# A change to a kernel

A Trainium2 kernel in raw Bass. Each change is traced through the code before it is run; then its result is given, and at the end why.

## The inputs

From the reference program:

~~~python
kernel_name = 'mk_vit_tower_cls_d1_tok_img4096_r4_da1356'
~~~

The reference program's inputs, by name, type and shape:

~~~text
x: float32 [64, 128, 64, 2]
cls_tok: float32 [1, 1, 1024]
L0_tok_log_dt: float32 [128]
L0_tok_B: float32 [128, 64, 2]
L0_tok_inv_A_real: float32 [128, 64]
L0_tok_A_imag: float32 [128, 64]
L0_attn_Lambda_ri: float32 [64, 2]
L0_attn_p_ri: float32 [64, 2]
L0_attn_q_ri: float32 [64, 2]
L0_attn_Vc_ri: float32 [64, 64, 2]
L0_attn_Ct_ri: float32 [1, 64, 2]
L0_attn_Bp: float32 [64, 1]
L0_attn_D: float32 [1]
L0_attn_log_step: float32 [1]
L0_ffn_W_base: float32 [1024, 1024]
L0_ffn_b_base: float32 [1024]
L0_ffn_W_router: float32 [8, 1024]
L0_ffn_b_router: float32 [8]
L0_ffn_lora_A: float32 [8, 1024, 16]
L0_ffn_lora_B: float32 [8, 16, 1024]
~~~

## The kernel

This version passes the check below. Parts that the changes do not touch are left out, as marked.

~~~python
from contextlib import ExitStack
import numpy as np
import concourse.bass as bass
from concourse import mybir
F32 = mybir.dt.float32
F32R = mybir.dt.float32r
I32 = mybir.dt.int32
U16 = mybir.dt.uint16
ALU = mybir.AluOpType
ACT = mybir.ActivationFunctionType
AX = mybir.AxisListType
P = 128
C = 64
H = 128
N = 64
L = 1024
NB = L // P
E = 8
RK = 16
ER = E * RK
AR = ER + E
WA = AR + L
CUTS = (0, 386, 774, WA)
NC = len(CUTS) - 1
TH = P // C
TILES = H // TH
NE, NF = 8, 16
PW = NB + NE + NF
EPS = 1e-5
MAGIC = 12582912.0
MAGIC13 = 1536.0
TWO_PI = float(np.float32(6.2831850))
# ... lines 33 to 41 left out
def shape_tables():
    f = np.float32
    ident = np.eye(P, dtype=f)
    power = np.concatenate([128 * np.arange(NB), 16 * np.arange(NE), np.arange(NF)])
    phase = np.zeros((P, PW))
    phase[0::2, 0:NB + NE] = 0.25
    powers = np.concatenate([np.broadcast_to(power, (P, PW)), phase], 1).astype(f)
    half = np.pi * np.arange(L) / L
    half = np.stack([np.cos(half), np.sin(half)]).astype(f)
# ... lines 51 to 53 left out
    twiddle = np.concatenate([np.cos(ang), -np.sin(ang)], 2) / L
    k = np.arange(1, E + 1)
    mean_of_top = np.tril(np.ones((E, E))) / k[:, None]
    sparse = np.concatenate([mean_of_top.ravel(), -1.0 / k])
    mask = np.triu(np.ones((P, P)))
# ... lines 59 to 65 stand in the diff
        "k_half": np.concatenate([half[0], half[1]], 1),
        "k_small": small.astype(f),
        "k_sparse": sparse.astype(f),
    }
def laid_out(a):
    def paired(m):
        return np.repeat(m, 2, axis=0)
    def halves(m):
        return np.tile(m.reshape(N, -1), (2, 1))
    def rows(v):
# ... lines 76 to 99 left out
def raw(t, offset, dims):
    return bass.AP(tensor=t.tensor, offset=offset, ap=[list(d) for d in dims])
def build(nc, a, out, dbg=None):
    with ExitStack() as ctx:
        def sb(name, shape, dt=F32):
            return ctx.enter_context(nc.sbuf_tensor(name, shape, dt))
# ... lines 106 to 109 left out
        with nc.sbuf_tensor("early", [P, 7, L], F32) as early:
            pass
        g_hi, g_lo = sb("g_hi", [P, TH, NB, C], F32R), sb("g_lo", [P, TH, NB, C], F32R)
        h1_lo = sb("h1_lo", [P, NB, P], F32R)
        h2_hi, h2_lo = sb("h2_hi", [P, 2, NB, P], F32R), sb("h2_lo", [P, 2, NB, P], F32R)
# ... lines 115 to 121 stand in the diff
        t_hi, t_lo = sb("t_hi", [P, L], F32R), sb("t_lo", [P, L], F32R)
        t_sum_hi, t_sum_lo = sb("t_sum_hi", [P, 5 * P], F32R), sb("t_sum_lo", [P, 5 * P], F32R)
        t_first = sb("t_first", [P, P])
        neg_cum = sb("neg_cum", [P, L])
        biases = sb("biases", [P, L + 2 * E + E * E])
        bias, b_router, sparse = biases[:, 0:L], biases[:, L:L + E], biases[:, L + E:]
        planes_t = sb("planes_t", [P, 7, P])
        cls_hi, cls_lo = sb("cls_hi", [P, NB], F32R), sb("cls_lo", [P, NB], F32R)
# ... lines 130 to 137 stand in the diff
        q_a, q_b = sb("q_a", [P, TH, P]), sb("q_b", [P, TH, P])
        q_hi, q_lo = sb("q_hi", [P, TH, P], F32R), sb("q_lo", [P, TH, P], F32R)
        h1_t = sb("h1_t", [P, NB, P])
        h1_hi = sb("h1_hi", [P, NB, P], F32R)
        h1, h2 = sb("h1", [P, L]), sb("h2", [P, L])
# ... lines 143 to 153 left out
        top_sums = sb("top_sums", [P, E, E])
        tau1 = sb("tau1", [P, 1])
# ... lines 156 to 162 stand in the diff
        p_b = psum("p_b", 1024)
        p_f = psum("p_f", NC * 512)
        names = ("ld_first ld_second ld_third ld_half ld_small ld_const ld_clst ld_cls ld_ar ld_lora ld_bias ld_x0 ld_x1 "
# ... lines 166 to 172 stand in the diff
                 "h1T h1_t h1hi h1lo h1cut h1go h1turn h1_sb mvar1 rs1 y_mm u_out u_added h2_s h2cut h2go h2turn h2_t h2hi h2lo mvar2 rs2 h2b "
                 "ar_mm base0 gated hwT hw_split u_done u_hi_s u_split o_mm fin").split()
        S = {n: sem(n) for n in names}
# ... lines 176 to 185 left out
        def pieces(space, widths):
            at, found = 0, []
# ... lines 188 to 191 left out
        LH = L // 2
# ... lines 193 to 209 left out
        ar_raw = ar_flat.rearrange("p (k n) -> p k n", k=NB)
# ... lines 211 to 219 left out
        inv_re, inv_im = h1[:, 0:LH], h2[:, 0:LH]
        t_rev = h2[:, :]
        w_raw = (h2_bias[:, 0, :], h2_bias[:, 1, :], res[:, 0, :], res[:, 1, :]) + tuple(early[:, i, :] for i in (3, 5, 4, 6))
        u = q_b[:, :, :].rearrange("p h b -> p (h b)")
        u_hi, u_lo = t_hi[:, 6 * P:8 * P], t_lo[:, 6 * P:8 * P]
# ... lines 225 to 232 stand in the diff
            return words.bitcast(U16).rearrange("p (l r) -> p r l", r=2)
        def by_head_psum(bank):
            return bank[:, :].rearrange("p (h a c) -> p h a c", h=TH, a=NB)
# ... lines 236 to 242 left out
        def bcast(ap, axis, count):
            shape = list(ap.shape)
            shape.insert(axis, count)
            return ap.unsqueeze(axis).broadcast_to(shape)
# ... lines 247 to 254 left out
        def step_chain(eng, name):
            count = [0]
            def own(ins):
                count[0] += 1
                ins.then_inc(S[name], 1)
            def start():
                count[0] = 0
                eng.sem_clear(S[name])
            own.start, own.wait = start, lambda: eng.wait_ge(S[name], count[0])
            return own
        mul, add, sub = ALU.mult, ALU.add, ALU.subtract
# ... lines 266 to 295 left out
        def _(sp):
            def load(dst, src, s):
                sp.dma_start(dst, src).then_inc(S[s], 16)
# ... lines 299 to 309 left out
            load(ident4[:, :], a["k_ident"], "ld_const")
            load(ar_flat, a["low_rank"], "ld_ar")
# ... lines 312 to 318 stand in the diff
                load(x_in[:, t % 2, :], x_tiles[:, t - 1, :], f"ld_x{t % 2}")
            load(lora_b, a["lora_b"], "ld_lora")
            for i in range(6, 8):
                load_w(i)
            load(biases[:, 0:L + E + E * E + E], raw(a["biases"], 0, [[0, P], [1, L + E + E * E + E]]), "ld_bias")
            sp.wait_ge(S["s4_sum"], 1)
            load(h1[:, :], raw(a["cls"], 0, [[0, P], [1, L]]), "ld_cls")
            sp.wait_ge(S["s4_ktc"], 1)
            sp.dma_start(raw(kpad, P, [[P, NB], [1, P]]), k_rows).then_inc(S["k_out"], 16)
            sp.wait_ge(S["k_out"], 32)
            sp.dma_start(t_rev, raw(kpad, 1, [[1, P], [1, L]])).then_inc(S["k_back"], 16)
            def load_x(t, par):
                load(x_in[:, par, :], x_tiles[:, bass.ds(t - 1, 1), :].rearrange("p t f -> p (t f)"), f"ld_x{par}")
            def store(t, par):
                for k in range(TH):
                    dst = out[:, bass.ds(TH * t + k - 1, 1), :].rearrange("c a l -> c (a l)")
                    sp.dma_start(dst, res[k * C:(k + 1) * C, par, :]).then_inc(S[f"stored{par}"], 16)
            def turn_h1(t):
                sp.wait_ge(S["h1cut"], t)
                sp.sem_inc(S["h1go"], 1)
                sp.dma_start_transpose(h1_turned[:, :, :], h1_halves[:, :, :].rearrange("p r l -> p (r l)"))\
                    .then_inc(S["h1turn"], 16)
            def turn_h2(t):
                sp.wait_ge(S["h2cut"], t)
                sp.sem_inc(S["h2go"], 1)
                sp.dma_start_transpose(h2_turned[:, :, :], h2_halves).then_inc(S["h2turn"], 16)
            sp.wait_ge(S["x_ps"], 1)
            load_x(3, 1)
            sp.wait_ge(S["x_ps"], 2)
            load_x(4, 0)
            turn_h1(1)
            sp.wait_ge(S["x_ps"], 3)
# ... lines 351 to 355 left out
            def turn(t, par, more):
                if more:
                    sp.wait_ge(S["x_ps"], t + 3)
# ... lines 359 to 363 left out
                sp.wait_ge(S["fin"], NC * t + NC)
# ... lines 365 to 370 left out
            sp.wait_ge(S["stored0"], 16 + 32 * (TILES // 2))
            sp.wait_ge(S["stored1"], 32 * (TILES // 2))
# ... lines 373 to 376 left out
        def sum_of_kernel(pe):
            for bank in range(2):
                cols = slice(512 * bank, 512 * bank + 512)
                last = pe.matmul(p_b[:, cols], ones[:, :], cum_blocks[:, cols], start=True, stop=True)
            last.then_inc(S["cum_mm"], 1)
        def sums_of_blocks(pe):
            for cols in (slice(0, 4 * P), slice(4 * P, 5 * P)):
                pe.matmul(p_b[:, cols], exch, t_rev[:, P + cols.start:P + cols.stop], start=True, stop=False)
                last = pe.matmul(p_b[:, cols], exch, t_rev[:, 3 * P + cols.start:3 * P + cols.stop], start=False, stop=True)
            last.then_inc(S["t_sum_s"], 1)
        def triangle(pe, bank, start, stop):
            hi = 4 * bank + 4
            for j in range(4 * bank, hi - 1):
                three(pe, p_a[:, j * P:hi * P], h1_hi[:, j, :], h1_lo[:, j, :], t_hi[:, 0:(hi - j) * P], t_lo[:, 0:(hi - j) * P],
                      start and j == 4 * bank, False)
            return pe.matmul(p_a[:, (hi - 1) * P:hi * P], h1_t[:, hi - 1, :], t_first[:, :], start=False, stop=stop)
# ... lines 393 to 400 stand in the diff
                pe.wait_ge(S["w_cent"], i + 1)
                if i in W_BEFORE:
                    pe.wait_ge(S["w_hi_s"], W_BEFORE[i] + 1)
                    pe.wait_ge(S["w_lo_s"], W_BEFORE[i] + 1)
                for k in range(NB):
                    last = pe.transpose(w_turned[i][:, k * P:(k + 1) * P], w_raw[i][:, k * P:(k + 1) * P], ident)
                last.then_inc(S["w_tr"], 1)
            pe.wait_ge(S["ld_const"], 16)
            turn_w(0)
            pe.wait_ge(S["p_chain"], 1)
            pe.wait_ge(S["ld_ar"], 16)
            for k in range(NB):
                last = pe.matmul(p_s[:, 256:256 + AR], ones[:, :], ar_raw[:, k, :], start=(k == 0), stop=(k == NB - 1))
            last.then_inc(S["ar_mean"], 1)
            turn_w(1)
# ... lines 416 to 429 stand in the diff
            pe.matmul(p_s[:, 64:80], dft_cos, at3[:, NB:3 * NB], start=True, stop=False)
            pe.matmul(p_s[:, 64:80], dft_sin, at3[:, 0:2 * NB], start=False, stop=True).then_inc(S["s4_b"], 1)
            pe.wait_ge(S["s4_k"], 1)
            pe.transpose(p_s[0:NB, 128:256], kern, ident).then_inc(S["s4_kt"], 1)
            turn_w(3)
            pe.wait_ge(S["w_hi_s"], 2)
            pe.wait_ge(S["w_lo_s"], 2)
            pe.wait_ge(S["k_back"], 16)
            pe.matmul(p_f[:, 0:512], exch, t_rev[:, 0:512], start=True, stop=True)
            pe.matmul(p_f[:, 512:6 * P], exch, t_rev[:, 512:6 * P], start=True, stop=True).then_inc(S["t_rev"], 1)
            pe.wait_ge(S["cum_blk"], 1)
            pe.wait_ge(S["w_hi_s"], 3)
            pe.wait_ge(S["w_lo_s"], 3)
# ... lines 443 to 446 left out
            pe.wait_ge(S["w_hi_s"], 4)
            pe.wait_ge(S["w_lo_s"], 4)
            def step(t, par, turn):
                n = t if isinstance(t, int) else None
                cur, feed, nxt = n is None or n <= TILES, n is None or n >= 1, n is None or n < TILES
                prv = 1 - par
                if cur:
                    pe.wait_ge(S["h1hi"], t + 1)
                    pe.wait_ge(S["h1lo"], t + 1)
                    if feed:
                        pe.wait_ge(S["h2_s"], 2 * t)
                    if n == 1:
# ... lines 459 to 471 stand in the diff
                    for i in range(2):
                        for x, out_block, at in ((2 + i, 4, 1 - i), (i, 6, 3 - i)):
                            last = three(pe, p_a[:, out_block * P:(out_block + 2) * P], h1_hi[:, x, :], h1_lo[:, x, :],
# ... lines 475 to 488 stand in the diff
                    pe.wait_ge(S["h2lo"], t)
                    feed_forward(t, prv, 0, n)
                if nxt:
# ... lines 492 to 494 left out
                    for h in range(TH):
                        g_of = [g[:, h, :, :].rearrange("p a c -> p (a c)") for g in (g_hi, g_lo)]
# ... lines 497 to 507 stand in the diff
                    pe.wait_ge(S["hw_split"], 2 * t)
                    if n == 1:
                        pe.wait_ge(S["lb_done"], 1)
                    for c in range(NC):
                        bank, w = product(c)
                        at = c * 512 + (AR if c == 0 else 0)
# ... lines 514 to 518 left out
            def feed_forward(t, prv, c, n):
                if n is None or n >= 2:
                    pe.wait_ge(S["fin"], NC * (t - 2) + c + 1)
                bank, w = product(c)
                for k in range(NB):
# ... lines 524 to 528 left out
                    last = three(pe, p_f[:, bank], h2_hi[:, prv, k, :], h2_lo[:, prv, k, :], wa_hi[:, k, w], wa_lo[:, k, w],
                                 k == 0, c == 0 and k == NB - 1)
                if c == 0:
                    last.then_inc(S["ar_mm"], 1)
            steps(pe, step)
        @block.scalar
        def _(act):
            def mean_w(i):
# ... lines 537 to 539 left out
                act.activation(neg_cum[:, :], w_raw[i], ACT.Copy, scale=-1.0 / L, accum_out=w_mean[:, i:i + 1]).then_inc(S["w_mean"], 1)
# ... lines 541 to 543 left out
            def high_w(i):
# ... lines 545 to 555 stand in the diff
            act.wait_ge(S["ld_clst"], 16)
            act.activation(cls_hi[:, :], cls_columns, ACT.Copy).then_inc(S["cls_s"], 1)
            act.activation(h1_t[:, :, :], bcast(cls_columns, 2, P), ACT.Copy).then_inc(S["h1_t"], 1)
            act.wait_ge(S["cls_s"], 2)
            act.activation(h1_hi[:, :, :], bcast(cls_hi[:, :].bitcast(F32), 2, P), ACT.Copy).then_inc(S["h1hi"], 1)
            act.activation(h1_lo[:, :, :], bcast(cls_lo[:, :].bitcast(F32), 2, P), ACT.Copy).then_inc(S["h1lo"], 1)
# ... lines 562 to 564 left out
            act.wait_ge(S["s4_re"], 1)
            act.activation(s4_cos, inv_re, ACT.Square).then_inc(S["s4_sq"], 1)
            act.wait_ge(S["s4_d"], 1)
            act.activation(s4_sin, inv_im, ACT.Square).then_inc(S["s4_sq"], 1)
# ... lines 569 to 571 left out
            act.activation(sin_om, phase, ACT.Sin).then_inc(S["ssm_s"], 1)
            act.activation(sin_half, phase, ACT.Sin, scale=0.5).then_inc(S["ssm_s"], 1)
# ... lines 574 to 577 left out
            act.activation(size_flat[:, 0:FIRST_HEADS * PW], size_flat[:, 0:FIRST_HEADS * PW], ACT.Exp).then_inc(S["size_done"], 1)
# ... lines 579 to 588 left out
            act.wait_ge(S["p_chain"], 3)
            act.activation(gate[:, 0:1], minus_half[:, :], ACT.Sin)
            def high_q(t):
                act.wait_ge(S["q_done"], t)
                act.activation(q_hi[:, :, :], q_a[:, :, :], ACT.Copy).then_inc(S["q_hi_s"], 1)
            def x_to_psum(t, par, turn):
                act.wait_ge(S[f"ld_x{par}"], 16 * (turn + 1))
                act.activation(x_psum, x_in[:, par, :], ACT.Copy).then_inc(S["x_ps"], 1)
            def high_g(t):
                act.wait_ge(S["g_done"], t)
                act.activation(flat(g_hi), flat(g_a), ACT.Copy).then_inc(S["g_hi_s"], 1)
            def high_h1(t):
                act.wait_ge(S["h1_t"], t + 1)
                act.activation(h1_hi[:, :, :], h1_t[:, :, :], ACT.Copy).then_inc(S["h1hi"], 1)
            def take_h1(t, bank):
                act.wait_ge(S["h1T"], t)
                act.activation(by_head(h1_t), by_head_psum(bank), ACT.Copy).then_inc(S["h1_t"], 1)
                high_h1(t)
            def part_h1(t):
                act.activation(h1_halves[:, :, :], halves_of(flat_t(h1_t)), ACT.Copy).then_inc(S["h1cut"], 1)
            act.wait_ge(S["cum_in"], 1)
            for r in range(NB):
                last = act.activation(cum_blocks[:, r * P:(r + 1) * P], mask, ACT.Identity, scale=kern[:, r:r + 1],
                                      bias=prefix[:, r:r + 1])
            last.then_inc(S["cum_blk"], 1)
            high_w(3)
# ... lines 615 to 655 stand in the diff
                if cur and feed:
                    act.wait_ge(S["h2_s"], 2 * t + 2)
                    act.wait_ge(S["h2lo"], t)
                    act.activation(h2_halves.rearrange("p (r l) -> p r l", r=2), halves_of(h2[:, :]), ACT.Copy).then_inc(S["h2cut"], 1)
# ... lines 660 to 684 stand in the diff
                if cur and feed:
                    act.wait_ge(S["h2turn"], 16 * t)
                    act.activation(halves_of(flat_t(h2_t)), h2_turned[:, :, :].rearrange("p (r k) c -> p r (k c)", r=2), ACT.Copy)\
                        .then_inc(S["h2_t"], 1)
                    act.wait_ge(S["h2_t"], t + 1)
                    act.activation(h2_hi[:, par, :, :], h2_t[:, :, :], ACT.Copy).then_inc(S["h2hi"], 1)
                if more:
                    high_q(t + 2)
            steps(act, step)
# ... lines 694 to 705 stand in the diff
                    .then_inc(S["u_done"], 1)
            def low_u(t):
                pool.wait_ge(S["u_hi_s"], t + 1)
                pool.tensor_tensor(u_lo, u, u_hi.bitcast(F32), ALU.subtract).then_inc(S["u_split"], 1)
            pool.wait_ge(S["cls_s"], 1)
            pool.tensor_tensor(cls_lo[:, :], cls_columns, cls_hi[:, :].bitcast(F32), ALU.subtract).then_inc(S["cls_s"], 1)
# ... lines 712 to 731 left out
            tt(turns_l, tmp, turns_h, sub)
            pool.sem_inc(S["turns"], 1)
            low_u(0)
            pool.wait_ge(S["ld_third"], 32)
# ... lines 736 to 749 stand in the diff
                    own(pool.tensor_tensor(uw_prod[:, k, :, :, :], power[:, par, :, :, 0:NB],
                                           bcast(planes_t[:, f:f + 2, heads(t)], 3, NB), ALU.mult))
                own.wait()
# ... lines 753 to 760 stand in the diff
                z1_sin, z1_cos = (power[:, par, k, :, NB + NE:PW] for k in range(2))
                for q, x, y in ((q_a, z16[0], z1_cos), (q_b, z16[1], z1_sin)):
                    own(pool.tensor_tensor(q[:, :, :].rearrange("p h (i j) -> p h i j", i=NE), bcast(x, 3, NF), bcast(y, 2, NE), ALU.mult))
                own.wait()
                pool.tensor_tensor(q_a[:, :, :], q_a[:, :, :], q_b[:, :, :], ALU.add).then_inc(S["q_done"], 1)
# ... lines 766 to 768 left out
            def low_q(t):
                pool.wait_ge(S["q_hi_s"], t)
                if not (isinstance(t, int) and t == 1):
                    pool.wait_ge(S["h1T"], t - 1)
                pool.tensor_tensor(q_lo[:, :, :], q_a[:, :, :], q_hi[:, :, :].bitcast(F32), ALU.subtract).then_inc(S["q_split"], 1)
            def low_g(t):
                pool.wait_ge(S["g_hi_s"], t)
                pool.tensor_tensor(flat(g_lo), flat(g_a), flat(g_hi).bitcast(F32), ALU.subtract).then_inc(S["g_split"], 1)
            def low_h2(t, par):
                pool.wait_ge(S["h2hi"], t + 1)
                if isinstance(t, int) and t < 2:
                    pool.wait_ge(S["w_tr"], 6 + 2 * t)
                pool.tensor_tensor(h2_lo[:, par, :, :], h2_t[:, :, :], h2_hi[:, par, :, :].bitcast(F32), ALU.subtract)\
                    .then_inc(S["h2lo"], 1)
            def make_rstd2(t, par):
                pool.wait_ge(S["mvar2"], t + 1)
                own(pool.tensor_tensor(v_eps[:, 1:2], mv2[:, 1:2], eps[:, :], ALU.add))
                own.wait()
                pool.tensor_tensor(rstd2[:, par, :], v_eps[:, 1:2], minus_half[:, :], ALU.pow).then_inc(S["rs2"], 1)
            def step(t, par, turn):
                n = t if isinstance(t, int) else None
                cur, feed, nxt = n is None or n <= TILES, n is None or n >= 1, n is None or n < TILES
                more = n is None or n < TILES - 1
# ... lines 792 to 794 left out
                if cur:
# ... lines 796 to 798 left out
                    own(pool.tensor_tensor(v_eps[:, 0:1], mv1[:, 1:2], eps[:, :], ALU.add))
                    own.wait()
                    pool.tensor_tensor(rstd1[:, :], v_eps[:, 0:1], minus_half[:, :], ALU.pow).then_inc(S["rs1"], 1)
# ... lines 802 to 811 stand in the diff
                    pool.wait_ge(S["h2_s"], 2 * t + 2)
                    if n is None or n >= 2:
                        pool.wait_ge(S["fin"], NC * (t - 1))
                    pool.tensor_tensor(h2_bias[:, par, :], h2[:, :], bias, ALU.add).then_inc(S["h2b"], 1)
                    if n != 0:
# ... lines 817 to 838 stand in the diff
            ts(one_cos, sin_half, 1.0, None, add)
# ... lines 840 to 855 left out
            tt(planes_t[:, 3, :], tmp, tmp2, add)
            ts(planes_t[:, 6, :], planes_t[:, 3, :], sign)
            tt(tmp, ei, across, mul)
            tt(tmp2, er, along, mul)
# ... lines 860 to 870 stand in the diff
            pool.wait_ge(S["ld_bias"], 16)
            steps(pool, step)
        @block.vector
        def _(dve):
# ... lines 875 to 886 left out
            dve.scalar_tensor_tensor(out=inv_im, in0=s4_cos, scalar=lam[:, 1:2], in1=inv_im, op0=mul, op1=sub).then_inc(S["s4_re"], 1)
            dve.wait_ge(S["s4_re"], 1)
            dve.sem_inc(S["s4_d"], 1)
# ... lines 890 to 901 left out
            dve.wait_ge(S["s4_sq"], 2)
# ... lines 903 to 906 left out
            dve.sem_inc(S["s4_v"], 1)
# ... lines 908 to 942 left out
            dve.sem_inc(S["s4_at"], 1)
            exp_poly(r, p, range(0, 4))
            dve.wait_ge(S["s4_b"], 1)
# ... lines 946 to 949 left out
            dve.sem_inc(S["s4_k"], 1)
            tt(prod[:, 0:NB * NB].rearrange("p (r q) -> p r q", r=NB), earlier.rearrange("p (r q) -> p r q", r=NB), bcast(kern, 1, NB), mul)
            dve.tensor_reduce(prefix, prod[:, 0:NB * NB].rearrange("p (r q) -> p r q", r=NB), AX.X, add).then_inc(S["cum_in"], 1)
            dve.wait_ge(S["s4_kt"], 1)
            dve.tensor_copy(k_rows, p_s[0:NB, 128:256]).then_inc(S["s4_ktc"], 1)
# ... lines 955 to 959 left out
            def low_w(i):
                dve.wait_ge(S["w_hi_s"], i + 1)
                cols = slice(AR + i * P, AR + (i + 1) * P)
                dve.tensor_tensor(wa_lo[:, :, cols], w_turned[i].rearrange("p (k o) -> p k o", k=NB),
                                  wa_hi[:, :, cols].bitcast(F32), sub).then_inc(S["w_lo_s"], 1)
            own = step_chain(dve, "v_step")
# ... lines 966 to 985 stand in the diff
                own(ins)
            def aggregate(s, mv, name):
                own.wait()
                dve.bn_aggr(mv[:, :], st[:, s, :, :].rearrange("p a b -> p (a b)")).then_inc(S[name], 1)
            def products(t, par):
                if not (isinstance(t, int) and t == 1):
                    dve.wait_ge(S["g_split"], t - 1)
                dve.wait_ge(S["x_ps"], t)
                dve.wait_ge(S["power_done"], t)
                for k, g in enumerate((g_a, g_b)):
                    x = x_psum[:, k * TH * C:(k + 1) * TH * C].rearrange("p (h c) -> p h c", h=TH)
                    ins = dve.tensor_tensor(g[:, :, :, :], bcast(x, 2, NB), bcast(uw[:, par, k, :, :], 3, C), mul)
                ins.then_inc(S["g_prod"], 1)
            def gate_step(prv):
# ... lines 1000 to 1009 left out
                dve.tensor_tensor(hw[:, :].rearrange("p (e r) -> p e r", e=E), p_f[:, 0:ER].rearrange("p (e r) -> p e r", e=E),
                                  bcast(gate[:, :], 2, RK), mul).then_inc(S["gated"], 1)
            def finish(prv, c, gated=True):
                at = 512 * c + (AR if c == 0 else 0)
# ... lines 1014 to 1017 left out
            def centre_low_rank():
                dve.wait_ge(S["ar_mean"], 1)
                dve.scalar_tensor_tensor(out=ar_raw, in0=bcast(p_s[:, 256:256 + AR], 1, NB), scalar=-1.0 / L, in1=ar_raw,
                                         op0=mul, op1=add).then_inc(S["ar_cent"], 1)
            def low_h1(t, bank):
                dve.wait_ge(S["h1hi"], t + 1)
                dve.tensor_tensor(by_head(h1_lo), by_head_psum(bank), by_head(h1_hi).bitcast(F32), sub).then_inc(S["h1lo"], 1)
            def step(t, par, turn):
                n = t if isinstance(t, int) else None
                cur, feed, nxt = n is None or n <= TILES, n is None or n >= 1, n is None or n < TILES
                more = n is None or n < TILES - 1
                prv = 1 - par
                own.start()
                def centre(half):
                    cols = slice(512 * half, 512 * half + 512)
                    dve.wait_ge(S["y_mm"], 2 * t + 1 + half)
# ... lines 1034 to 1039 left out
                if cur:
                    if feed:
                        dve.wait_ge(S["h1_sb"], t)
                        stats(h1, 0)
# ... lines 1044 to 1049 stand in the diff
                    own(dve.tensor_tensor(p_a[:, 4 * P:6 * P], p_a[:, 4 * P:6 * P], u_y[:, :], sub))
                    dve.tensor_tensor(p_a[:, 6 * P:8 * P], p_a[:, 6 * P:8 * P], u_y[:, :], add).then_inc(S["u_added"], 1)
# ... lines 1052 to 1056 left out
                    if feed:
                        dve.wait_ge(S["h2b"], t)
                    residual(0)
                    own.wait()
# ... lines 1061 to 1070 stand in the diff
                    stats(h2, 1)
                    aggregate(1, mv2, "mvar2")
                if feed:
# ... lines 1074 to 1076 left out
                    if n is None or n >= 3:
                        dve.wait_ge(S[f"stored{prv}"], 32 * turn - 16 * par)
# ... lines 1079 to 1084 left out
                if n == 1:
                    dve.wait_ge(S["lb_hi_s"], 1)
                    dve.tensor_tensor(lb_lo[:, :], lora_b, lb_hi[:, :].bitcast(F32), sub).then_inc(S["lb_done"], 1)
                if n in (2, 3):
# ... lines 1089 to 1095 stand in the diff
                    dve.tensor_tensor(hw_lo[:, :], hw_psum, hw_hi[:, :].bitcast(F32), sub).then_inc(S["hw_split"], 1)
                if more and n != 0:
                    products(t + 2, par)
                if feed:
# ... lines 1100 to 1102 left out
            own.start()
            low_w(0)
# ... lines 1105 to 1124 stand in the diff
_INS = ["x", "cls_tok", "L0_tok_log_dt", "L0_tok_B", "L0_tok_inv_A_real", "L0_tok_A_imag", "L0_attn_Lambda_ri",
        "L0_attn_p_ri", "L0_attn_q_ri", "L0_attn_Vc_ri", "L0_attn_Ct_ri", "L0_attn_Bp", "L0_attn_D",
# ... lines 1127 to 1141 left out
~~~

## The check

Each version is built for the chip and then run in the instruction-level simulator with its race detector on. The run must end, and the outputs must be finite and agree with the reference within bounds. A version can fail by a data race, a semaphore race, a deadlock, NaN or inf, wrong values, a read of memory that it has not written, or a refusal by the build. The simulator fills memory that was never written with NaN and refuses most reads of bytes that still belong to an earlier tile. The race detector takes semaphore waits and drains, with what follows from them, as order. Queue order serves between TensorE's matmuls and transposes, except in the row-tile case below; on another engine it does not order a compute instruction's write after an earlier compute instruction's read, whatever the distance. It also counts as data races, when nothing orders them, two engines on one PSUM bank and 32-partition quadrant, reads included; two matmuls from different row tiles of one tiling mode into one bank and quadrant; and two Pool instructions in which different Q7 cores both read or both write the same 16 partitions, the cores being counted from each operand's start partition. A wait on an engine's compute instruction covers its earlier compute instructions. Most reads of SBUF or PSUM bytes last written under another tensor's name are refused, padding included.

## Change 1, to the kernel above

~~~diff
--- before.py
+++ after.py
@@ -59,7 +59,7 @@
     sign = np.where(np.arange(P) % 2, -1.0, 1.0)[:, None]
     earlier = np.broadcast_to(np.tril(np.ones((NB, NB)), -1).reshape(1, -1), (P, NB * NB))
     small = np.concatenate([half[0].reshape(P, NB), half[1].reshape(P, NB), twiddle.reshape(P, NB * 2 * NB), sign, mask, earlier], 1)
-    half = np.repeat(half.reshape(2, P, 2, NB // 2).transpose(0, 2, 1, 3).reshape(2, 2, L // 2), N, axis=1)
+    half = np.repeat(half.reshape(2, 2, L // 2), N, axis=1)
     return {
         "k_ident": np.concatenate([ident, ident[::-1], np.cos(ps), np.sin(ps)], 1).astype(f),
         "k_powers": powers,
@@ -115,7 +115,6 @@
         ident4 = sb("ident4", [P, 4 * P])
         ident, exch = ident4[:, 0:P], ident4[:, P:2 * P]
         dft_cos, dft_sin = ident4[:, 2 * P:3 * P], ident4[:, 3 * P:4 * P]
-        ones_r = sb("ones_r", [P, P], F32R)
         ones = sb("ones", [P, P])
         wa_hi, wa_lo = sb("wa_hi", [P, NB, WA], F32R), sb("wa_lo", [P, NB, WA], F32R)
         lb_hi, lb_lo = sb("lb_hi", [P, L], F32R), sb("lb_lo", [P, L], F32R)
@@ -130,8 +129,8 @@
         size = sb("size", [P, H, PW])
         powers = sb("powers", [P, 2 * PW])
         x_in = sb("x_in", [P, 2, 2 * TH * C])
-        turn_f, turn_l, turn_k = (sb(n, [P, TH, PW]) for n in ("turn_f", "turn_l", "turn_k"))
-        angle, wave = sb("angle", [P, 2, TH, PW]), sb("wave", [P, 2, TH, PW])
+        turn_f, turn_l, turn_k = (sb(n, [P, 2 * TH, PW]) for n in ("turn_f", "turn_l", "turn_k"))
+        angle, wave = sb("angle", [P, 2, 2 * TH, PW]), sb("wave", [P, 2, 2 * TH, PW])
         power = sb("power", [P, 2, 2, TH, PW])
         uw_prod, uw = sb("uw_prod", [P, 2, 2, TH, NB]), sb("uw", [P, 2, 2, TH, NB])
         g_a, g_b = sb("g_a", [P, TH, NB, C]), sb("g_b", [P, TH, NB, C])
@@ -156,7 +155,7 @@
         hw = sb("hw", [P, ER])
         hw_hi, hw_lo = sb("hw_hi", [P, P], F32R), sb("hw_lo", [P, P], F32R)
         w_mean = sb("w_mean", [P, NB])
-        zero_row = sb("zero_row", [1, P])
+        zero_row = q_a[0:1, 0, :]
         kpad = nc.dram_tensor("kpad", [1, P + L], F32, kind="Internal").ap()
         p_x = psum("p_x", 512)
         p_a = psum("p_a", 1024)
@@ -166,7 +165,7 @@
                  "ld_w0 ld_w1 ld_w2 ld_w3 ld_w4 ld_w5 ld_w6 ld_w7 k_out k_back stored0 stored1 "
                  "v_chain g_chain p_chain v_step g_step "
                  "exp_done em1_done alpha_s a_sum a_abs turns ssm_r ssm_s planes_done size_e size_done "
-                 "s4_re s4_d s4_sq s4_v s4_half s4_sum s4_at s4_b s4_k s4_kt s4_ktc cum_in cum_mm cum_done "
+                 "s4_re s4_d s4_sq s4_v s4_sum s4_at s4_b s4_k s4_kt s4_ktc cum_in cum_mm cum_done "
                  "t_rev t_hi_s t_first_s t_split t_sum_s t_sum_hi_s t_sum_done lb_hi_s lb_done "
                  "w_mean w_cent cls_s h2_tr cum_blk w_tr w_hi_s w_lo_s ar_mean ar_cent ar_hi_s ar_done size_rest rest_done "
                  "angles waves turn_low power_done x_ps g_prod g_done g_hi_s g_split q_done q_hi_s q_split "
@@ -225,8 +224,8 @@
         cls_columns = top_sums[:, 0, :]
         k_rows = hw[0:NB, :]
         x_tiles = a["x"].rearrange("p t k h c -> p t (k h c)")
-        def heads(t):
-            return bass.ds(TH * (t - 1), TH)
+        def heads(t, tiles=1):
+            return bass.ds(TH * (t - 1), TH * tiles)
         def flat(t):
             return t[:, :, :, :].rearrange("p h a c -> p (h a c)")
         def halves_of(words):
@@ -312,7 +311,7 @@
             for i in range(1, 4):
                 load_w(i)
             sp.wait_ge(S["p_chain"], 2)
-            sp.dma_start(raw(kpad, 0, [[P, 1], [1, P]]), zero_row[:, :]).then_inc(S["k_out"], 16)
+            sp.dma_start(raw(kpad, 0, [[P, 1], [1, P]]), zero_row).then_inc(S["k_out"], 16)
             for i in range(4, 6):
                 load_w(i)
             for t in (1, 2):
@@ -393,8 +392,8 @@
         def product(c):
             return slice(512 * c, 512 * c + CUTS[c + 1] - CUTS[c]), slice(CUTS[c], CUTS[c + 1])
         p_s = p_f[:, 1024:1536]
-        w_turned = tuple({"a": p_a[:, :], "b": p_b[:, :], "f": p_f[:, 0:1024]}[bank] for bank in "afbafffb")
-        W_BEFORE = {3: 0, 5: 4, 6: 5}
+        w_turned = tuple({"a": p_a[:, :], "b": p_b[:, :], "f": p_f[:, 0:1024]}[bank] for bank in "afbaffbf")
+        W_BEFORE = {3: 0, 5: 4, 7: 5}
         @block.tensor
         def _(pe):
             def turn_w(i):
@@ -416,14 +415,11 @@
             pe.wait_ge(S["s4_v"], 1)
             z = z_ends.rearrange("p (j r) -> p j r", r=3)
             for q in range(NB):
-                half, nth = divmod(q, NB // 2)
-                rows = slice(half * N, half * N + N)
-                o = p_s[:, NB * q:NB * q + NB].rearrange("p (j r) -> p j r", r=2)
-                if q == NB // 2:
-                    last.then_inc(S["s4_half"], 1)
-                    pe.wait_ge(S["s4_half"], 1)
-                pe.matmul(o, inv_re[rows, nth::NB // 2], z[rows, :, 1:3], start=True, stop=False)
-                last = pe.matmul(o, inv_im[rows, nth::NB // 2], z[rows, :, 0:2], start=False, stop=True)
+                for half in range(2):
+                    rows = slice(half * N, half * N + N)
+                    o = p_s[rows, NB * q:NB * q + NB].rearrange("p (j r) -> p j r", r=2)
+                    pe.matmul(o, inv_re[rows, q::NB], z[rows, :, 1:3], start=True, stop=False)
+                    last = pe.matmul(o, inv_im[rows, q::NB], z[rows, :, 0:2], start=False, stop=True)
             last.then_inc(S["s4_sum"], 1)
             turn_w(2)
             pe.wait_ge(S["s4_at"], 1)
@@ -459,13 +455,13 @@
                         pe.wait_ge(S["h2_t"], 1)
                     triangle(pe, 0, True, True).then_inc(S["y_mm"], 1)
                     if n == 0:
-                        turn_w(4)
                         pe.wait_ge(S["cum_done"], 1)
                         sums_of_blocks(pe)
                     if n == 1:
                         turn_w(6)
+                    triangle(pe, 1, True, False)
+                    if n == 1:
                         turn_w(7)
-                    triangle(pe, 1, True, False)
                     if n == 0:
                         pe.wait_ge(S["t_sum_hi_s"], 1)
                         pe.wait_ge(S["t_sum_done"], 1)
@@ -475,14 +471,18 @@
                                          t_sum_hi[:, at * P:(at + 2) * P], t_sum_lo[:, at * P:(at + 2) * P],
                                          False, i == 1 and out_block == 6)
                     if n == 1:
-                        pe.wait_ge(S["w_hi_s"], NB)
-                        pe.wait_ge(S["w_lo_s"], NB)
+                        pe.wait_ge(S["w_hi_s"], 7)
+                        pe.wait_ge(S["w_lo_s"], 7)
                     pe.wait_ge(S["u_split"], t + 1)
                     for i in range(2):
                         last = three(pe, u_psum, u_hi[:, i * P:(i + 1) * P], u_lo[:, i * P:(i + 1) * P],
                                      t_hi[:, (4 - i) * P:(6 - i) * P], t_lo[:, (4 - i) * P:(6 - i) * P], i == 0, i == 1)
                     last.then_inc(S["y_mm"], 1)
+                if n == 0:
+                    turn_w(4)
                 if n == 1:
+                    pe.wait_ge(S["w_hi_s"], NB)
+                    pe.wait_ge(S["w_lo_s"], NB)
                     pe.wait_ge(S["ar_done"], 1)
                 if feed:
                     pe.wait_ge(S["h2hi"], t)
@@ -497,11 +497,11 @@
                         last = three(pe, p_b[:, h * 512:(h + 1) * 512], q_hi[:, h, :], q_lo[:, h, :], *g_of, True, True)
                     last.then_inc(S["h1T"], 1)
                 if n == 0:
-                    turn_w(5)
                     pe.wait_ge(S["h2_s"], 2)
                     for k in range(NB):
                         last = pe.transpose(p_a[:, k * P:(k + 1) * P], h2[:, k * P:(k + 1) * P], ident)
                     last.then_inc(S["h2_tr"], 1)
+                    turn_w(5)
                 if feed:
                     feed_forward(t, prv, 1, n)
                     feed_forward(t, prv, 2, n)
@@ -545,11 +545,12 @@
                 act.wait_ge(S["w_tr"], i + 1)
                 act.activation(wa_hi[:, :, AR + i * P:AR + (i + 1) * P], w_turned[i].rearrange("p (k o) -> p k o", k=NB), ACT.Copy)\
                     .then_inc(S["w_hi_s"], 1)
-            def waves(t):
-                act.wait_ge(S["angles"], t)
+            def waves(t, tiles=1):
+                n = TH * tiles
+                act.wait_ge(S["angles"], t + tiles - 1)
                 if not (isinstance(t, int) and t == 1):
                     act.wait_ge(S["power_done"], t - 1)
-                act.activation(wave[:, :, :, :], angle[:, :, :, :], ACT.Sin, scale=TWO_PI).then_inc(S["waves"], 1)
+                act.activation(wave[:, :, 0:n, :], angle[:, :, 0:n, :], ACT.Sin, scale=TWO_PI).then_inc(S["waves"], tiles)
             def high_u(t):
                 act.wait_ge(S["u_done"], t + 1)
                 act.activation(u_hi, u, ACT.Copy).then_inc(S["u_hi_s"], 1)
@@ -615,41 +616,46 @@
             x_to_psum(1, 1, 0)
             act.wait_ge(S["t_rev"], 1)
             act.activation(t_hi[:, 0:6 * P], p_f[:, 0:6 * P], ACT.Copy).then_inc(S["t_hi_s"], 1)
-            waves(1)
+            waves(1, 2)
             centre_w(6)
             centre_w(7)
             act.wait_ge(S["cum_mm"], 1)
             act.wait_ge(S["w_mean"], NB)
             act.activation(neg_cum[:, :], p_b[:, :], ACT.Copy, scale=-1.0).then_inc(S["cum_done"], 1)
             high_q(1)
-            high_w(4)
             act.wait_ge(S["t_sum_s"], 1)
             act.activation(t_sum_hi[:, :], p_b[:, 0:5 * P], ACT.Copy).then_inc(S["t_sum_hi_s"], 1)
-            high_g(1)
-            waves(2)
             act.wait_ge(S["ld_lora"], 16)
             act.activation(lb_hi[:, :], lora_b, ACT.Copy).then_inc(S["lb_hi_s"], 1)
+            high_g(1)
             def step(t, par, turn):
                 n = t if isinstance(t, int) else None
                 cur, feed, nxt = n is None or n <= TILES, n is None or n >= 1, n is None or n < TILES
                 more = n is None or n < TILES - 1
+                if n == 1:
+                    high_g(2)
                 if cur and feed:
                     act.wait_ge(S["h1turn"], 16 * t)
                     act.wait_ge(S["h2_s"], 2 * t)
                     act.activation(halves_of(h1[:, :]), h1_turned[:, :, :].rearrange("p (r k) c -> p r (k c)", r=2), ACT.Copy)\
                         .then_inc(S["h1_sb"], 1)
-                if nxt and feed:
+                if nxt and (n is None or n >= 2):
                     high_g(t + 1)
                 if n == 1:
-                    waves(3)
+                    waves(3, 2)
                 if more:
                     act.wait_ge(S["g_prod"], t + 1)
                     x_to_psum(t + 2, par, turn + 1)
+                if n == 0:
+                    act.wait_ge(S["ar_cent"], 1)
+                    act.activation(wa_hi[:, :, 0:AR], ar_raw, ACT.Copy).then_inc(S["ar_hi_s"], 1)
                 if cur:
                     act.wait_ge(S["y_mm"], 2 * t + 2)
                     if feed:
                         act.wait_ge(S["u_added"], t)
                     act.activation(u_y[:, :], u_psum, ACT.Copy).then_inc(S["u_out"], 1)
+                if n == 0:
+                    high_w(4)
                 if n in (3, 4):
                     act.wait_ge(S["size_rest"], n - 2)
                     act.activation(rest[n - 3], rest[n - 3], ACT.Exp).then_inc(S["rest_done"], 1)
@@ -660,25 +666,23 @@
                 if nxt:
                     take_h1(t + 1, p_b)
                     if n == 0:
-                        high_w(5)
                         act.wait_ge(S["h2_tr"], 1)
                         act.activation(flat_t(h2_t), p_a[:, :], ACT.Copy).then_inc(S["h2_t"], 1)
                         act.wait_ge(S["h2_t"], 1)
                         act.wait_ge(S["w_tr"], 5)
                         act.activation(h2_hi[:, par, :, :], h2_t[:, :, :], ACT.Copy).then_inc(S["h2hi"], 1)
-                        act.wait_ge(S["ar_cent"], 1)
-                        act.activation(wa_hi[:, :, 0:AR], ar_raw, ACT.Copy).then_inc(S["ar_hi_s"], 1)
+                        high_w(5)
                     high_u(t + 1)
+                    part_h1(t + 1)
                     if n == 0:
                         high_w(6)
                         high_w(7)
-                    part_h1(t + 1)
                 if feed:
                     act.wait_ge(S["hwT"], t)
                     if n is None or n >= 2:
                         act.wait_ge(S["o_mm"], NC * (t - 1))
                     act.activation(hw_hi[:, :], hw_psum, ACT.Copy).then_inc(S["hw_split"], 1)
-                if n is None or 0 < n < TILES - 2:
+                if n is None or 1 < n < TILES - 2:
                     waves(t + 3)
                 if n == 1:
                     act.wait_ge(S["w_tr"], 7)
@@ -694,12 +698,14 @@
         @block.gpsimd
         def _(pool):
             pool.memset(ones[:, :], 1.0).then_inc(S["p_chain"], 1)
-            pool.memset(zero_row[:, :], 0.0).then_inc(S["p_chain"], 1)
+            pool.memset(zero_row, 0.0).then_inc(S["p_chain"], 1)
             pool.memset(minus_half[:, :], -0.5).then_inc(S["p_chain"], 1)
             pool.memset(eps[:, :], EPS).then_inc(S["p_chain"], 1)
             ts, tt, stt, exp_reduce, exp_poly, exp_scale = arithmetic(pool, chain(pool, "g_chain"), scratch)
             def make_u(t):
-                if not (isinstance(t, int) and (t == 0 or t >= TILES)):
+                if isinstance(t, int) and t == 1:
+                    pool.wait_ge(S["q_done"], 1)
+                elif not (isinstance(t, int) and (t == 0 or t >= TILES)):
                     pool.wait_ge(S["q_done"], t + 1)
                 pool.wait_ge(S["h1_t"], t + 1)
                 pool.tensor_tensor(u.rearrange("p (k c) -> p k c", k=2), h1_t[:, 2:4, :], h1_t[:, 0:2, :], ALU.subtract)\
@@ -736,14 +742,15 @@
             pool.wait_ge(S["ld_small"], 16)
             ts(b_sign, b_swap, sign)
             own = step_chain(pool, "g_step")
-            def turns_low(t):
-                pool.tensor_tensor(turn_l[:, :, :], bcast(planes_t[:, 2, heads(t)], 2, PW), bcast(powers[:, 0:PW], 1, TH), ALU.mult)\
-                    .then_inc(S["turn_low"], 1)
-            def make_powers(t, par):
+            def turns_low(t, tiles=1):
+                n = TH * tiles
+                pool.tensor_tensor(turn_l[:, 0:n, :], bcast(planes_t[:, 2, heads(t, tiles)], 2, PW), bcast(powers[:, 0:PW], 1, n), ALU.mult)\
+                    .then_inc(S["turn_low"], tiles)
+            def make_powers(t, par, at=0):
                 pool.wait_ge(S["waves"], t)
                 if not isinstance(t, int):
                     pool.wait_ge(S["rest_done"], 2)
-                own(pool.tensor_tensor(power[:, par, :, :, :], wave[:, :, :, :], bcast(size[:, heads(t), :], 1, 2), ALU.mult))
+                own(pool.tensor_tensor(power[:, par, :, :, :], wave[:, :, TH * at:TH * at + TH, :], bcast(size[:, heads(t), :], 1, 2), ALU.mult))
                 own.wait()
                 for k in range(2):
                     f = 3 + 2 * k
@@ -753,8 +760,8 @@
                 last = pool.tensor_tensor(uw[:, par, :, :, :], uw_prod[:, :, 0, :, :], uw_prod[:, :, 1, :, :], ALU.add)
                 last.then_inc(S["power_done"], 1)
             def make_q(t, par):
-                if isinstance(t, int) and t == 1:
-                    pool.wait_ge(S["u_split"], 1)
+                if isinstance(t, int) and t <= 2:
+                    pool.wait_ge(S["u_split"], t)
                 else:
                     pool.wait_ge(S["u_split"], t - 1)
                 z16 = [power[:, par, k, :, NB:NB + NE] for k in range(2)]
@@ -802,10 +809,13 @@
                 if nxt and (n is None or n >= 2):
                     low_g(t + 1)
                 if n == 0:
-                    make_powers(2, 0)
-                if more:
+                    pool.wait_ge(S["ar_hi_s"], 1)
+                    pool.tensor_tensor(wa_lo[:, :, 0:AR], ar_raw, wa_hi[:, :, 0:AR].bitcast(F32), ALU.subtract).then_inc(S["ar_done"], 1)
+                if n == 1:
+                    make_powers(3, 1)
+                if more and n != 0:
                     make_q(t + 2, par)
-                if n is None or n < TILES - 2:
+                if n is None or 1 < n < TILES - 2:
                     pool.wait_ge(S["angles"], t + 2)
                     turns_low(t + 3)
                 if cur:
@@ -817,22 +827,24 @@
                         make_rstd2(t, par)
                 if nxt:
                     make_u(t + 1)
+                    if n == 0:
+                        low_h2(0, 0)
                     low_u(t + 1)
                 if n == 0:
-                    low_h2(0, 0)
-                    pool.wait_ge(S["ar_hi_s"], 1)
-                    pool.tensor_tensor(wa_lo[:, :, 0:AR], ar_raw, wa_hi[:, :, 0:AR].bitcast(F32), ALU.subtract).then_inc(S["ar_done"], 1)
+                    make_q(2, 0)
+                    pool.wait_ge(S["angles"], 2)
+                    turns_low(3, 2)
                     make_g(2)
+                    low_q(2)
                     make_rstd2(0, 0)
-                    low_q(2)
                     low_g(2)
-                if n is None or n < TILES - 2:
-                    make_powers(t + 3, 1 - par)
+                if n is None or 0 < n < TILES - 2:
+                    make_powers(t + 3, 1 - par, 1 if n == 1 else 0)
                 if more and n != 0:
                     make_g(t + 2)
                 if cur and n != 0:
                     low_h2(t, par)
-            turns_low(1)
+            turns_low(1, 2)
             pool.wait_ge(S["ssm_s"], 2)
             tt(sin_half, sin_half, sin_half, mul)
             ts(sin_half, sin_half, -2.0)
@@ -860,11 +872,10 @@
             tt(planes_t[:, 4, :], tmp, tmp2, sub)
             ts(planes_t[:, 5, :], planes_t[:, 4, :], sign, -1.0, mul, mul)
             own.start()
-            pool.wait_ge(S["angles"], 1)
-            turns_low(2)
             pool.wait_ge(S["size_done"], 1)
             make_powers(1, 1)
             make_q(1, 1)
+            make_powers(2, 0, 1)
             make_g(1)
             low_q(1)
             low_g(1)
@@ -966,20 +977,21 @@
             def then(ins):
                 own(ins)
                 own.wait()
-            def phases(t):
-                hs = heads(t)
-                then(dve.tensor_tensor(turn_f[:, :, :], bcast(planes_t[:, 1, hs], 2, PW), bcast(powers[:, 0:PW], 1, TH), mul))
-                then(dve.tensor_tensor(turn_f[:, :, :], turn_f[:, :, :], bcast(powers[:, PW:2 * PW], 1, TH), add))
-                dve.wait_ge(S["turn_low"], t)
-                then(dve.tensor_tensor(turn_k[:, :, :], turn_f[:, :, :], turn_l[:, :, :], add))
-                then(dve.tensor_scalar(turn_k[:, :, :], turn_k[:, :, :], MAGIC, -MAGIC, add, add))
-                then(dve.tensor_tensor(turn_f[:, :, :], turn_f[:, :, :], turn_k[:, :, :], sub))
+            def phases(t, tiles=1):
+                n, hs = TH * tiles, heads(t, tiles)
+                f, k, low = (buf[:, 0:n, :] for buf in (turn_f, turn_k, turn_l))
+                then(dve.tensor_tensor(f, bcast(planes_t[:, 1, hs], 2, PW), bcast(powers[:, 0:PW], 1, n), mul))
+                then(dve.tensor_tensor(f, f, bcast(powers[:, PW:2 * PW], 1, n), add))
+                dve.wait_ge(S["turn_low"], t + tiles - 1)
+                then(dve.tensor_tensor(k, f, low, add))
+                then(dve.tensor_scalar(k, k, MAGIC, -MAGIC, add, add))
+                then(dve.tensor_tensor(f, f, k, sub))
                 if not (isinstance(t, int) and t == 1):
                     dve.wait_ge(S["waves"], t - 1)
-                then(dve.tensor_tensor(angle[:, 0, :, :], turn_f[:, :, :], turn_l[:, :, :], add))
-                then(dve.tensor_scalar(turn_k[:, :, :], angle[:, 0, :, :], 0.25, None, ALU.is_gt))
-                dve.scalar_tensor_tensor(out=angle[:, 1, :, :], in0=angle[:, 0, :, :], scalar=0.25, in1=turn_k[:, :, :],
-                                         op0=add, op1=sub).then_inc(S["angles"], 1)
+                then(dve.tensor_tensor(angle[:, 0, 0:n, :], f, low, add))
+                then(dve.tensor_scalar(k, angle[:, 0, 0:n, :], 0.25, None, ALU.is_gt))
+                dve.scalar_tensor_tensor(out=angle[:, 1, 0:n, :], in0=angle[:, 0, 0:n, :], scalar=0.25, in1=k,
+                                         op0=add, op1=sub).then_inc(S["angles"], tiles)
             def stats(src, s):
                 for half in range(2):
                     ins = dve.bn_stats(st[:, s, half, :], src[:, 512 * half:512 * half + 512])
@@ -1044,6 +1056,8 @@
                         aggregate(0, mv1, "mvar1")
                     dve.wait_ge(S["mvar1"], t + 1)
                     centre(0)
+                    if n == 0:
+                        centre_low_rank()
                     centre(1)
                     own.wait()
                     dve.wait_ge(S["u_out"], t + 1)
@@ -1061,10 +1075,10 @@
                     dve.wait_ge(S["u_added"], t + 1)
                     residual(1)
                     if n == 0:
+                        low_w(4)
                         low_h1(1, p_b)
+                        products(2, 0)
                         low_w(5)
-                        centre_low_rank()
-                        products(2, 0)
                     if feed:
                         dve.wait_ge(S["rs2"], t)
                     dve.wait_ge(S["h2_s"], 2 * t + 2)
@@ -1089,7 +1103,9 @@
                     hs = slice(FIRST_HEADS + (n - 2) * REST, FIRST_HEADS + (n - 1) * REST)
                     dve.tensor_tensor(size[:, hs, :], bcast(alpha[:, hs], 2, PW), bcast(powers[:, 0:PW], 1, REST),
                                       mul).then_inc(S["size_rest"], 1)
-                if n is None or n < TILES - 2:
+                if n == 0:
+                    phases(3, 2)
+                elif n is None or 1 < n < TILES - 2:
                     phases(t + 3)
                 if feed:
                     dve.wait_ge(S["hw_split"], 2 * t - 1)
@@ -1105,20 +1121,17 @@
             low_w(1)
             low_w(2)
             dve.wait_ge(S["turns"], 1)
-            phases(1)
+            phases(1, 2)
             low_w(3)
             dve.wait_ge(S["t_hi_s"], 1)
             dve.tensor_tensor(t_lo[:, 0:6 * P], p_f[:, 0:6 * P], t_hi[:, 0:6 * P].bitcast(F32), sub).then_inc(S["t_split"], 1)
             dve.tensor_copy(t_first[:, :], p_f[:, 0:P]).then_inc(S["t_first_s"], 1)
             products(1, 1)
-            own.start()
-            phases(2)
-            dve.wait_ge(S["t_sum_hi_s"], 1)
-            dve.tensor_tensor(t_sum_lo[:, :], p_b[:, 0:5 * P], t_sum_hi[:, :].bitcast(F32), sub).then_inc(S["t_sum_done"], 1)
             dve.wait_ge(S["ld_cls"], 16)
             stats(h1, 0)
             aggregate(0, mv1, "mvar1")
-            low_w(4)
+            dve.wait_ge(S["t_sum_hi_s"], 1)
+            dve.tensor_tensor(t_sum_lo[:, :], p_b[:, 0:5 * P], t_sum_hi[:, :].bitcast(F32), sub).then_inc(S["t_sum_done"], 1)
             dve.wait_ge(S["ld_bias"], 16)
             dve.wait_ge(S["cum_done"], 1)
             steps(dve, step)
~~~

### Trace

1. Hunks in order.
- `half` in `shape_tables` is laid out as two blocks of 512.
- `ones_r` is dropped.
- `turn_*`, `angle` and `wave` grow to `2 * TH` heads.
- `zero_row` becomes `q_a[0:1, 0, :]`, and the SP DMA and Pool memset follow it.
- Semaphore `s4_half` goes.
- `heads` takes `tiles`.
- `w_turned` goes from "afbafffb" to "afbaffbf", and `W_BEFORE` becomes {3:0, 5:4, 7:5}.
- The S4 matmuls are split by output rows.
- `turn_w(4)` to `turn_w(7)` move, and so do their waits.
- `waves`, `phases`, `turns_low` and `make_powers` work on pairs (1,2) and (3,4).
- `high_w(4)`, `high_w(5)`, `low_w(4)`, `low_w(5)`, the low-rank centring and split, `make_q(2)`, `low_h2(0)`, `make_rstd2(0)` and `high_g` move.

2. S4 indices. The old layout put l = 8p + 4h + nth in half h, column 4p + nth. The new one puts l = 512h + j. `inv_re[rows, q::NB]` takes 64 columns j = q + 8m, so l = 8(64h + m) + q, and the output partition must be 64h + m. `p_s[rows, ...]` with rows 64h to 64h+63 is exactly that, in the old column group `NB*q`. First, q=0 h=0: l = 0, 8, ..., 504 to partitions 0-63. Last, q=7 h=1: l = 519, ..., 1023 to 64-127. The values agree.

3. Do the two halves collide without `s4_half`? The row tile at 0 writes quadrants 0 and 1; the row tile at 64 writes 2 and 3. The Trainium skill's PSUM page makes collisions and zero regions per bank and quadrant, so a `start=True` in one half does not clear the other. Within a half, the start matmul is followed by its accumulating partner before the next start there. No printed line still waits on `s4_half`.

4. `zero_row` in `q_a`: can `make_q(1, 1)` overwrite it while the DMA reads? SP waits `k_out` 32, which is both DMAs complete, then issues the `k_back` load. PE waits `k_back` 16 and increments `t_rev`. ACT waits `t_rev` 1 before `waves(1, 2)`. `make_powers(1, 1)` waits `waves` 1, and `make_q` follows it. That chain orders the write. Whether an unseen alias uses `q_a` early is not printed.

5. Pair counts. `turns_low(1, 2)` gives `turn_low` 2; `phases(1, 2)` waits 2 and gives `angles` 2; `waves(1, 2)` waits 2 and gives `waves` 2. `make_powers(1, 1)` reads wave heads 0:2 and `make_powers(2, 0, 1)` reads 2:4, for `power_done` 2.
Second pair: `turns_low(3, 2)` waits `angles` 2; `phases(3, 2)` waits `turn_low` 4 and `waves` 2 before writing angle; `waves(3, 2)` waits `angles` 4 and `power_done` 2.
Then n=2: `turns_low(5)` waits `angles` 4; `phases(5)` waits `turn_low` 5 and `waves` 4; `waves(5)` waits `power_done` 4, given by `make_powers(4, 0, 1)` at the end of Pool step 1. `make_powers(5, 1, 0)` reads heads 0:2 again. From n=2 on, one tile per step as before; the last is n=61 for tile 64.

6. `uw_prod` in the back-to-back `make_powers`: the second one's `own.wait()` covers the earlier `last`. `uw[:, 1]` is rewritten by `make_powers(3, 1)` in step 1, after `products(1)`; `make_g(1)` needed that product, though its body is left out. `uw[:, 0]` is in the same position with tile 4 and `make_g(2)`.

7. `q_b` doubles as `u`. `make_u(1)` now waits only `q_done` 1, and `make_q(2, 0)` waits `u_split` 2. Pool step 0 issues `make_u(1)`, `low_h2(0, 0)`, `low_u(1)`, `make_q(2, 0)`, so no cycle appears there. `low_u` waits `u_hi_s` 2, so ACT's read of u is finished too. Is `q_a` free? The `q_split` 1 reader ran before `h1T` 1, `h1_t` 2 follows, and `make_u(1)` waits `h1_t` 2. At step 1, `make_u(2)` waits `q_done` 3, from `make_q(3)` in the same step.

8. PSUM for the transposed weights.
- W4 in f (banks 0, 1 of `p_f`): after the step 0 triangles, which consume `t_hi`, `t_lo` and `t_first`, so the reads of the reversed kernel came first. The exact waits (lines 443-446) are not printed.
- W5 in f: waits `w_hi_s` 5 and `w_lo_s` 5.
- W6 in b at n=1: the earlier readers of `p_b` are `take_h1(1)` and `low_h1(1)`; PE has waited `h1hi` 2 and `h1lo` 2.
- W7 in f: waits 6 and 6, and nothing has fed `p_f` yet.

The u matmul waits 7 and 7, which fits `u_psum` in `p_b`, though its definition is not printed. `feed_forward` waits NB on both before writing `p_f`.

9. Raw weights lie under `h2_hi` and `h2_lo`: W4 is early 3 = h2_hi[0], W5 is early 5 = h2_lo[0], W6 is h2_hi[1], W7 is h2_lo[1]. ACT waits `w_tr` 5 before h2_hi[0] and 7 before h2_hi[1]; `low_h2` waits 6 and then 8. All four are covered.

10. Deadlock, step 0. ACT goes `ar_cent`, `u_out`, `high_w(4)` (`w_tr` 5, issued by PE after the u matmuls), `take_h1(1)`, `h2_tr`, `high_w(5)` (`w_tr` 6). PE's `turn_w(5)` follows the `h2_tr` transposes and needs `w_lo_s` 5. DVE gives that by `low_w(4)` after `residual(1)`, and the same residual supplies `h2_s` 2. `low_w(5)` then waits `w_hi_s` 6; `products(2, 0)` before it needs `power_done` 2 and `x_ps` 2, both already available. `centre_low_rank` waits only `ar_mean`, after `centre(0)` on `y_mm` 1.

11. Deadlock, crossing into step 1. ACT's `high_w(6)` and `high_w(7)` at the end of step 0 need `w_tr` 7 and 8, which PE issues in step 1 before the u matmul. Those need `h1hi` 2, `h1lo` 2, `h2_t` 1 and `w_lo_s` 6, all from step 0. Only then does ACT run `high_q(2)`, releasing Pool's `low_q(2)` and `make_rstd2(0)`, and in step 1 `high_g(2)`, releasing `low_g(2)`. Does PE need Pool past `u_split` 2 before `turn_w(7)`? No; `u_split` 2 precedes those Pool waits. `low_w(6)` and `low_w(7)` are in left-out lines. The passing order demanded both before the u matmul, and the new waits ask no more of them.

12. Low-rank split. DVE reads `p_s` in bank 2 of `p_f`, while PE writes W4 only in banks 0 and 1, so they do not meet. ACT waits `ar_cent`, Pool waits `ar_hi_s`, and PE waits `ar_done` before `feed_forward`.

13. Space. Three turn buffers add 256 B each and two wave buffers 512 B each, 1792 B. Removing `ones_r` and `zero_row` returns 1024 B. Growth is 768 B; the total cannot be formed.

14. Weighing. No printed line yields a failure. The riskiest new access is W6 in `p_b` at n=1, closed by PE's waits `h1hi` and `h1lo` at t+1 before it and by `w_hi_s`, `w_lo_s` 7 after it. Next is `zero_row` in `q_a`, closed by the `k_out`, `k_back`, `t_rev`, `waves` chain. The remaining doubt is in unseen aliases. The forecast is that the version passes.

Verdict before the run: it passes the check (chance of passing: 80 in 100).

### Result

The version passed the check. It also gave the right result on a Trainium2 chip.

## Why change 1 passed

A near version deadlocked:

~~~text
DeadlockException: Deadlock detected!
simulate(): machine quiescent with 15 timeline(s) still parked — deadlock:
  Core 0: PL waits for an instruction of its own.
  The program has branches, so an instruction said to be still to come may never run.
  Core 0: PL is stuck at I-2602 (EventSemaphore, just before kernel.py:709): q_done (Sem186) is 1 and must be >= 2. PL I-2613 (TensorTensor, kernel.py:7
~~~

From that version to this one:

~~~diff
--- before.py
+++ after.py
@@ -704,5 +704,7 @@
             ts, tt, stt, exp_reduce, exp_poly, exp_scale = arithmetic(pool, chain(pool, "g_chain"), scratch)
             def make_u(t):
-                if not (isinstance(t, int) and (t == 0 or t >= TILES)):
+                if isinstance(t, int) and t == 1:
+                    pool.wait_ge(S["q_done"], 1)
+                elif not (isinstance(t, int) and (t == 0 or t >= TILES)):
                     pool.wait_ge(S["q_done"], t + 1)
                 pool.wait_ge(S["h1_t"], t + 1)
@@ -759,6 +761,6 @@
                 last.then_inc(S["power_done"], 1)
             def make_q(t, par):
-                if isinstance(t, int) and t == 1:
-                    pool.wait_ge(S["u_split"], 1)
+                if isinstance(t, int) and t <= 2:
+                    pool.wait_ge(S["u_split"], t)
                 else:
                     pool.wait_ge(S["u_split"], t - 1)
~~~

The fragile place is the memory shared by `q_b` and `u`. `make_q` uses `q_b` as scratch, and `u` is a view of `q_b`, so Pool must alternate the two uses. Before the change `make_q(2)` came ahead of `make_u(1)` in step 0, so waiting for `q_done` 2 was met. The change puts `make_u(1)` and `low_u(1)` first and `make_q(2, 0)` after them.

With the old general rule, `pool.wait_ge(S["q_done"], t + 1)`, `make_u(1)` asks for `q_done` 2. Only Pool's own `make_q` raises it, and the second one is still behind that wait in Pool's queue. The near version's message says this: "PL waits for an instruction of its own", `q_done` is 1 and must be >= 2.

The special case `pool.wait_ge(S["q_done"], 1)` asks only for what `make_q(1, 1)` has given, which is all `u` needs before it overwrites `q_b`. The second hunk makes `make_q(2, 0)` wait for `u_split` 2, so `low_u(1)` has finished reading `u`. Waiting only for 1 would leave Pool's write after its own read unordered, likely a data race (not run).

The deciding rule, that a queue cannot pass a wait whose increment stands behind it, is in the code and the message.

The trace in hindsight. Step 7 decided it: it named the order `make_u(1)`, `low_u(1)`, `make_q(2, 0)` and both new waits, and saw that no cycle arises. It did not say that the old `t + 1` would have been one.

Step 1 is false where it says "`turn_w(4)` to `turn_w(7)` move": the call `turn_w(6)` stays in place; its bank changes, from f to b, and its `W_BEFORE` wait goes, the entry passing to 7. Nothing later rests on that. The recounted values in steps 2, 5, 8, 9 and 13 hold.

Steps 4, 6, 8 and 11 leaned on left-out lines (aliases of `q_a`, the body of `make_g`, `u_psum`, and `low_w(6)` and `low_w(7)`). The pass settles those doubts for the check; the chip gave the right result.

To carry over. When a change reorders two producers on one queue that share a buffer, recheck each wait whose count is raised by that same queue: the awaited increment must already stand ahead of the wait, and the reverse wait must still cover the last reader.
